# A change to a kernel

A Trainium2 kernel in raw Bass. Each change is traced through the code before it is run; then its result is given, and at the end why.

## The inputs

From the reference program:

~~~python
kernel_name = 'mk_seq_postln_d1_jaxref_r8_9f6494'
_drawn_inputs = setup_inputs
def setup_inputs(seed: int=0):
    np.random.seed(seed)
    _w = jnp.asarray
    def _L0_attn_setup():
        import jax, jax.numpy as jnp
        import numpy as np
        import math
        DIM = 128
        NUM_HEADS = 16
        HEAD_DIM = DIM // NUM_HEADS
        BATCH = 4
        SEQ = 512
        def _feature_map(x, R):
            x = x / math.sqrt(HEAD_DIM)
            proj = jnp.einsum('bhnd,dm->bhnm', x, R)
            sq_norm = jnp.sum(x * x, axis=-1, keepdims=True)
            return jnp.exp(proj - 0.5 * sq_norm)
        key = jax.random.key(seed)
        ks = jax.random.split(key, 10)
        s = 1.0 / math.sqrt(DIM)
        return {'x': jax.random.normal(ks[0], (BATCH, SEQ, DIM), dtype=jnp.float32), 'Wq': jax.random.normal(ks[1], (DIM, DIM), dtype=jnp.float32) * s, 'bq': jax.random.normal(ks[2], (DIM,), dtype=jnp.float32) * 0.01, 'Wk': jax.random.normal(ks[3], (DIM, DIM), dtype=jnp.float32) * s, 'bk': jax.random.normal(ks[4], (DIM,), dtype=jnp.float32) * 0.01, 'Wv': jax.random.normal(ks[5], (DIM, DIM), dtype=jnp.float32) * s, 'bv': jax.random.normal(ks[6], (DIM,), dtype=jnp.float32) * 0.01, 'Wo': jax.random.normal(ks[7], (DIM, DIM), dtype=jnp.float32) * s, 'bo': jax.random.normal(ks[8], (DIM,), dtype=jnp.float32) * 0.01, 'R': jax.random.normal(ks[9], (HEAD_DIM, HEAD_DIM), dtype=jnp.float32) * 0.4}
    _L0_attn_in = _L0_attn_setup()
    def _L0_ffn_setup():
        import jax, jax.numpy as jnp
        import numpy as np
        E, H, I, K = (8, 128, 256, 2)
        B, S = (4, 256)
        key = jax.random.key(seed)
        k1, k2, k3, k4 = jax.random.split(key, 4)
        x = jax.random.normal(k1, (B, S, H), dtype=jnp.float32)
        router_w = jax.random.uniform(k2, (E, H), dtype=jnp.float32, minval=-1.0, maxval=1.0) / np.sqrt(H).astype(np.float32)
        w13 = jax.random.normal(k3, (E, H, 2 * I), dtype=jnp.float32) * 0.02
        w2 = jax.random.normal(k4, (E, I, H), dtype=jnp.float32) * 0.02
        return {'x': x, 'router_w': router_w, 'w13': w13, 'w2': w2}
    _L0_ffn_in = _L0_ffn_setup()
    _d = {'L0_attn_x': _L0_attn_in['x'], 'L0_attn_Wq': _L0_attn_in['Wq'], 'L0_attn_bq': _L0_attn_in['bq'], 'L0_attn_Wk': _L0_attn_in['Wk'], 'L0_attn_bk': _L0_attn_in['bk'], 'L0_attn_Wv': _L0_attn_in['Wv'], 'L0_attn_bv': _L0_attn_in['bv'], 'L0_attn_Wo': _L0_attn_in['Wo'], 'L0_attn_bo': _L0_attn_in['bo'], 'L0_attn_R': _L0_attn_in['R'], 'L0_ffn_router_w': _L0_ffn_in['router_w'], 'L0_ffn_w13': _L0_ffn_in['w13'], 'L0_ffn_w2': _L0_ffn_in['w2']}
    _x0 = _d['L0_attn_x']
    _d['L0_attn_x'] = jax.random.normal(jax.random.fold_in(jax.random.key(seed), 1), (32, 256, 128), dtype=_x0.dtype)
    del _x0
    return _d
def setup_inputs(seed=0):
    import zlib
    import numpy as np
    out = dict(_drawn_inputs(seed))
    spreads = {}
    factors = {'L0_attn_bq': 8.0,
     'L0_attn_bk': 8.0,
     'L0_attn_bo': 8.0,
     'L0_ffn_router_w': 8.0,
     'L0_ffn_w13': 8.0,
     'L0_ffn_w2': 8.0}
    for name, (base, spread) in spreads.items():
        noise = np.random.default_rng([zlib.crc32(name.encode()), seed]).standard_normal(out[name].shape)
        drawn = base * np.exp(spread * noise) if base else spread * noise
        out[name] = jnp.asarray(drawn.astype(out[name].dtype))
    for name, factor in factors.items():
        out[name] = (out[name] * factor).astype(out[name].dtype)
    return out
~~~

## The kernel

This version passes the check below. Parts that the changes do not touch are left out, as marked.

~~~python
from contextlib import ExitStack
import numpy as np
import concourse.bass as bass
from concourse import mybir
ALU = mybir.AluOpType
ACT = mybir.ActivationFunctionType
F32 = mybir.dt.float32
F32R = mybir.dt.float32r
BF16 = mybir.dt.bfloat16
U32 = mybir.dt.uint32
I32 = mybir.dt.int32
AX_X = mybir.AxisListType.X
P = 128
DIM = 128
HEADS = 16
HEAD_DIM = DIM // HEADS
BATCHES, SEQ = 32, 256
TOKENS = BATCHES * SEQ
EXPERTS = 8
INNER = 256
TOP_K = 2
LN_EPS = 1e-5
GT = 4
GROUPS = TOKENS // (GT * P)
TILES = TOKENS // P
HALVES = 2
HALF_GROUPS = GROUPS // HALVES
CONSTANTS = 10
PAYLOAD = 4
ROW = DIM + PAYLOAD
CHOICES = TOP_K * TOKENS
HALF_CHOICES = CHOICES // HALVES
UNROLL = 12
BLOCKS = -(-(HALF_CHOICES // P + EXPERTS - 1) // UNROLL) * UNROLL
REGION = TOKENS // HALVES + P
HALF_ROWS = EXPERTS * REGION + UNROLL * P
FILLS = HALVES * (EXPERTS + UNROLL)
TURNS = HALVES * BLOCKS // UNROLL
LEAD = 4
HALF_PAIRS = HALF_GROUPS // 2
QUADS = HALF_GROUPS // 4
FIRST_PAIRS = TURNS // 2 + 1
def moe_kernel(nc, x, weights_fold, weights_rest, w13, w2, out):
    with ExitStack() as ctx:
        def sb(name, shape, dt=F32):
            return ctx.enter_context(nc.sbuf_tensor(name, shape, dt))
        def bank(name, shape, dt=F32):
            return ctx.enter_context(nc.psum_tensor(name, shape, dt))
        def sem(name):
            return ctx.enter_context(nc.semaphore(name))
        sorted_rows = nc.dram_tensor("sorted_rows", [HALVES * HALF_ROWS, ROW], F32, kind="Internal").ap()
        expert_out = nc.dram_tensor("expert_out", [CHOICES + FILLS * P, DIM], F32, kind="Internal").ap()
# ... lines 53 to 69 left out
        before = sb("before", [P, P], BF16)
# ... lines 71 to 86 left out
        x_all = sb("x_all", [P, TILES, DIM])
# ... lines 88 to 143 left out
        pair_in = sb("pair_in", [P, 4, 2, TOP_K, 2 * DIM])
        stats2 = sb("stats2", [P, 4, GT, 6])
        meanvar2 = sb("meanvar2", [P, 4, GT, 2])
        var_eps2 = sb("var_eps2", [P, 4, GT])
        rstd2 = sb("rstd2", [P, 4, GT])
        shift2 = sb("shift2", [P, 4, GT])
        B = [bank(f"bank{n}", [P, 512]) for n in range(8)]
# ... lines 151 to 158 left out
        pair_loaded = [sem(f"pair_loaded{b}") for b in range(4)]
        out_stored = sem("out_stored")
# ... lines 161 to 174 left out
        f_add, f_stat, f_mv, f_eps, f_rstd, f_shift, f_fin = (sem(n) for n in ("f_add", "f_stat", "f_mv", "f_eps", "f_rstd", "f_shift", "f_fin"))
        x_tok = x.rearrange("(n h) (p t) d -> n p h t d", n=GROUPS, h=2, t=2)
        def x_group(n):
            return x_all[:, n * GT:(n + 1) * GT, :].rearrange("p (h t) d -> p h t d", h=2)
        def live(g):
            return not isinstance(g, int) or 0 <= g < GROUPS
        def first(g):
            return isinstance(g, int) and g == 0
        def bc(ap, axis, shape):
            return ap.unsqueeze(axis).to_broadcast(shape)
        def constants_stand(eng):
            eng.wait_ge(c_dve, CONSTANTS)
        def known(eng, value):
            return value if isinstance(value, int) else eng.compute_val(value)
        def stage_a_turns(eng, turn):
            def straight(lo, hi, h):
                for i in range(lo, hi):
                    turn(i, h, i % 2)
            def pairs(lo, hi, h):
                with eng.Fori(lo, hi, 2) as i:
                    turn(i, h, lo % 2)
                    turn(i + 1, h, (lo + 1) % 2)
# ... lines 197 to 203 left out
        def _(sp):
# ... lines 205 to 218 left out
            def load_groups(lo, hi):
                with sp.Fori(lo, hi) as n:
                    group = x_tok[bass.ds(n, 1)].rearrange("n p h t d -> (n p) h t d")
                    constants_stand(sp)
                    sp.wait_ge(pe_xT, n)
                    sp.dma_start(x_in_v, group).then_inc(xg_in, 16)
            def fill(h):
                sp.wait_ge(fill_ready, h + 1)
                for s in scattered:
                    sp.wait_ge(s, (h + 1) * (16 * HALF_CHOICES // P // 2))
                starts = nc.values_load_multi_w_load_instructions(
                    fill_at[0:1, h, :], (mybir.EngineType.SP,), min_val=0, max_val=HALVES * HALF_ROWS - P,
                    skip_runtime_bounds_check_because="a region has a block's rows to spare")[1]
                for e in range(EXPERTS):
                    sp.dma_start(sorted_rows[bass.ds(starts[e], P), :], fill_rows[:, h * EXPERTS + e, :]
                                 ).then_inc(filled[h], 16)
            load_groups(3, 5)
            sp.wait_ge(fill_rows_ready, 1)
            for h in range(HALVES):
                lo = h * HALF_ROWS + EXPERTS * REGION
                dst = sorted_rows[lo:lo + UNROLL * P, :].rearrange("(u p) r -> p u r", p=P)
                sp.dma_start(dst, fill_rows[:, HALVES * EXPERTS + h * UNROLL:HALVES * EXPERTS + (h + 1) * UNROLL, :]
                             ).then_inc(dummy_out, 16)
            load_groups(5, GROUPS)
            fill(0)
            def load_turn(i):
                rows = nc.values_load_multi_w_load_instructions(
                    blk_row[0:1, bass.ds(i * UNROLL, UNROLL)], (mybir.EngineType.SP,),
                    min_val=0, max_val=HALVES * HALF_ROWS - P,
                    skip_runtime_bounds_check_because="a block lies in its expert's region or among the stand-ins")[1]
                for u in range(UNROLL):
                    if not (isinstance(i, int) and i == 0):
                        weighted = known(sp, (i - 1) * UNROLL + u + 1)
                        constants_stand(sp)
                        sp.wait_ge(d_yw, weighted)
                    sp.dma_start(blk_in[:, u, :], sorted_rows[bass.ds(rows[u], P), :]).then_inc(blk_loaded[u], 16)
            sp.wait_ge(dummy_out, 16 * HALVES)
            sp.wait_ge(table_ready, 1)
            sp.wait_ge(filled[0], 16 * EXPERTS)
            load_turn(0)
            with sp.Fori(1, 3) as i:
                load_turn(i)
            fill(1)
            with sp.Fori(3, TURNS // 2) as i:
                load_turn(i)
            sp.wait_ge(table_ready, 2)
            sp.wait_ge(filled[1], 16 * EXPERTS)
            load_turn(TURNS // 2)
            pair = expert_out[0:CHOICES, :].rearrange("(n h p t) d -> n p h (t d)", n=GROUPS, h=2, p=P)
            def load_pair(b, g, again):
                if again is not None:
                    read = known(sp, again)
                    constants_stand(sp)
                    sp.wait_ge(f_add, read)
                src = pair[g] if isinstance(g, int) else \
                    pair[bass.ds(g, 1)].rearrange("n p h e -> (n p) h e")
                sp.dma_start(pair_in[:, b, :, :, :].rearrange("p h a b -> p h (a b)"), src
                             ).then_inc(pair_loaded[b], 16)
            load_turn(FIRST_PAIRS)
            for u in range(UNROLL):
                sp.wait_ge(blk_stored[u], 16 * (TURNS // 2))
            load_pair(0, 0, None)
            load_pair(1, 1, None)
            with sp.Fori(1, HALF_PAIRS) as m:
                load_turn(FIRST_PAIRS + m)
                load_pair(0, 2 * m, 2 * m - 1)
                load_pair(1, 2 * m + 1, 2 * m)
            load_turn(TURNS - 1)
            for u in range(UNROLL):
                sp.wait_ge(blk_stored[u], 16 * TURNS)
            sp.wait_ge(f_add, HALF_GROUPS)
            with sp.Fori(QUADS, 2 * QUADS) as q:
                for b in range(4):
                    load_pair(b, 4 * q + b, 4 * q + b - 3)
            sp.wait_ge(out_stored, 16 * GROUPS)
        @block.gpsimd
        def _(pool):
            nc.gpsimd.memset(ident[:, :], 0.0).then_inc(c_pool, 1)
            nc.gpsimd.memset(before[:, :], 1.0).then_inc(c_pool, 1)
# ... lines 298 to 324 left out
            def turn(i, h, par):
                c, d = i - 2, i - 3
                def scatter(t, k):
                    pool.indirect_dma_start(
                        out=sorted_rows[:, :],
                        out_offset=bass.IndirectOffsetOnAxis(
                            ap=slots[:, 1 - par, t, k:k + 1], axis=0),
                        in_=rows_now[:, 1 - par, t, :],
                        in_offset=None).then_inc(scattered[1 - par], 16)
                if live(c):
                    pool.wait_ge(dv_eps, c + 1)
# ... lines 336 to 342 left out
                        scatter(t, 0)
                        scatter(t, 1)
            pool.wait_ge(c_dve, CONSTANTS)
            stage_a_turns(pool, turn)
            def inverse_std(b, g, again):
                if again is not None:
                    pool.wait_ge(f_fin, again)
                pool.wait_ge(f_eps, g + 1)
                nc.gpsimd.tensor_tensor(rstd2[:, b, :], var_eps2[:, b, :], minus_half[:, :],
                                        ALU.pow).then_inc(f_rstd, 1)
            def store_turn(i, m=None):
                for u in range(UNROLL):
                    if m is not None and u in (4, 8):
                        b = u // 4 - 1
                        inverse_std(b, 2 * m + b, None if isinstance(m, int) and m == 0 else 2 * m + b - 1)
                    read = known(pool, i * 2 + (1 if u < UNROLL // 2 else 2))
                    weighted = known(pool, i * UNROLL + u + 1)
                    constants_stand(pool)
                    pool.wait_ge(d_pay, read)
                    pool.wait_ge(d_yw, weighted)
                    pool.indirect_dma_start(
                        out=expert_out[:, :],
                        out_offset=bass.IndirectOffsetOnAxis(ap=blk_dst[:, u:u + 1], axis=0),
                        in_=blk_out[:, u, :], in_offset=None).then_inc(blk_stored[u], 16)
            with pool.Fori(0, FIRST_PAIRS) as i:
                store_turn(i)
# ... lines 369 to 371 left out
            store_turn(TURNS - 1)
            pool.wait_ge(f_fin, HALF_GROUPS)
            with pool.Fori(QUADS, 2 * QUADS) as q:
                for b in range(4):
                    inverse_std(b, 4 * q + b, 4 * q + b - 3)
        @block.scalar
        def _(act):
            act.wait_ge(c_pe, 2)
            nc.scalar.activation(wqrT[:, :], B[0][:, 0:P], ACT.Copy).then_inc(c_act, 1)
            nc.scalar.activation(wkrT[:, :], B[1][:, 0:P], ACT.Copy).then_inc(c_act, 1)
            nc.scalar.activation(bqr[:, :], B[0][:, P:P + 1], ACT.Copy).then_inc(c_act, 1)
            nc.scalar.activation(bkr[:, :], B[1][:, P:P + 1], ACT.Copy).then_inc(c_act, 1)
            act.wait_ge(rest_in, 16)
            nc.scalar.activation(router_s[:, :], router_in, ACT.Copy, scale=2.0).then_inc(c_act, 1)
            act.wait_ge(c_act, 5)
            def round_weights(experts):
                for e in experts:
                    nc.scalar.activation(w13_hi[:, e, :], w13_s[:, e, :], ACT.Copy, scale=2.0).then_inc(w13_h, 1)
            def turn(i, h, par):
                n, a, b, c = i + 1, i, i - 1, i - 2
                if live(a):
                    act.wait_ge(pe_q, a + 1)
                    nc.scalar.activation(q_sq[:, :], B[1][:, :], ACT.Square, bias=bq_s[:, :]).then_inc(ac_q2, 1)
                if live(b):
                    act.wait_ge(pe_kT, b + 1)
                    nc.scalar.activation(k_tok[:, :, :], B[3][:, :].rearrange("p (t d) -> p t d", t=GT),
                                         ACT.Copy).then_inc(ac_kT, 1)
                if live(a):
                    act.wait_ge(pe_k, a + 1)
                    nc.scalar.activation(k_sq[:, :], B[2][:, :], ACT.Square, bias=bk_s[:, :]).then_inc(ac_k2, 1)
                if live(c):
                    act.wait_ge(dv_shift, c + 1)
                    if not (isinstance(c, int) and c < 2):
                        act.wait_ge(scattered[par], (c - par) * (8 * TOP_K * GT))
                    for t in range(GT):
                        st = nc.scalar.activation(rows_now[:, par, t, 0:DIM], resid[:, t, :], ACT.Identity,
                                                  bias=shift[:, t:t + 1], scale=rstd[:, t:t + 1])
                    st.then_inc(ac_rows, 1)
                if live(a):
                    act.wait_ge(pe_fq, a + 1)
                    if not first(a):
                        act.wait_ge(pe_att, a)
                    nc.scalar.activation(q_feat[:, :], B[1][:, :], ACT.Exp, bias=bqr[:, :]).then_inc(ac_fq, 1)
                if live(c):
                    act.wait_ge(pe_x2T, c + 1)
                    nc.scalar.activation(x2T[:, :, :], B[6][:, :].rearrange("p (t d) -> p t d", t=GT),
                                         ACT.Copy).then_inc(ac_x2T, 1)
                if live(a):
                    act.wait_ge(pe_fk, a + 1)
                    nc.scalar.activation(k_feat[:, :], B[2][:, :], ACT.Exp, bias=bkr[:, :]).then_inc(ac_fk, 1)
                if live(b):
                    act.wait_ge(pe_attT, b + 1)
                    nc.scalar.activation(attnT[:, :, :], B[4][:, :].rearrange("p (t d) -> p t d", t=GT),
                                         ACT.Copy).then_inc(ac_attT, 1)
                if live(n):
                    act.wait_ge(pe_xT, n + 1)
                    nc.scalar.activation(xT[:, :], B[0][:, :], ACT.Copy).then_inc(ac_xT, 1)
                if live(c):
                    act.wait_ge(dv_gap, c + 1)
                    nc.scalar.activation(exp8[:, :, :], gap8[:, :, :], ACT.Exp).then_inc(ac_exp8, 1)
                if isinstance(i, int) and 0 <= i < 4:
                    act.wait_ge(w13_in, 16)
                    round_weights(range(i * EXPERTS // 4, (i + 1) * EXPERTS // 4))
            stage_a_turns(act, turn)
            def silu(j, u):
                act.wait_ge(d_h, j + 1)
                nc.scalar.activation(silu_g[:, u % 2, :], B[u % 2][:, 0:INNER], ACT.Silu).then_inc(d_silu, 1)
            def hidden_out(j, u):
                act.wait_ge(d_hT, j + 1)
                nc.scalar.activation(hiddenT[:, u % 2, :], B[2 + u % 2][:, 0:INNER], ACT.Copy).then_inc(d_hTc, 1)
            def round_x(j, u):
                act.wait_ge(d_xT, j + 1)
                nc.scalar.activation(blk_xT_hi[:, u % 2, :], B[4 + u % 2][:, 0:P], ACT.Copy).then_inc(d_xTh, 1)
            out_v = out.rearrange("(n h) (p t) d -> n p h t d", n=GROUPS, h=2, t=2)
            def finish(b, g):
                shifted = known(act, g + 1)
                constants_stand(act)
                act.wait_ge(f_shift, shifted)
                mine = x_all[:, bass.ds(g * GT, GT), :]
                for t in range(GT):
                    st = nc.scalar.activation(mine[:, t, :], mine[:, t, :], ACT.Identity,
                                              bias=shift2[:, b, t:t + 1], scale=rstd2[:, b, t:t + 1])
                st.then_inc(f_fin, 1)
                act.wait_ge(f_fin, g + 1)
                dst = out_v[g] if isinstance(g, int) else out_v[bass.ds(g, 1)].rearrange("n p h t d -> (n p) h t d")
                act.dma_start(dst, mine.rearrange("p (h t) d -> p h t d", h=2)).then_inc(out_stored, 16)
            def expert_turn(i, start, end, m=None):
                if start:
                    round_x(0, 0)
                    round_x(1, 1)
                for u in range(UNROLL):
                    j = i * UNROLL + u
                    silu(j, u)
                    if not (end and u >= UNROLL - 2):
                        round_x(j + 2, u)
                    if not (start and u == 0):
                        hidden_out(j - 1, (u - 1) % 2)
                    if m is not None and u in (UNROLL - 3, UNROLL - 1):
                        which = (u - UNROLL + 3) // 2
                        finish(which, 2 * m + which)
            expert_turn(0, True, False)
            with act.Fori(1, FIRST_PAIRS) as i:
                expert_turn(i, False, False)
            expert_turn(FIRST_PAIRS, False, False, 0)
            with act.Fori(1, HALF_PAIRS) as m:
                expert_turn(m + FIRST_PAIRS, False, False, m)
            expert_turn(TURNS - 1, False, True)
            hidden_out(TURNS * UNROLL - 1, 1)
            with act.Fori(QUADS, 2 * QUADS) as q:
                for b in range(4):
                    finish(b, 4 * q + b)
        @block.vector
        def _(dve):
            dve.wait_ge(c_pool, 8)
            hm = head_mask[:, :, :].rearrange("p h d -> p (h d)")
            nc.vector.tensor_scalar(neg_half_sum[:, :], hm, -0.5 / HEAD_DIM, None, ALU.mult).then_inc(c_dve, 1)
            nc.vector.tensor_copy(iota_e[:, :], iota_ei[:, :]).then_inc(c_dve, 1)
            nc.vector.tensor_copy(tok2_f[:, :], tok2_i[:, :]).then_inc(c_dve, 1)
            nc.vector.tensor_copy(region_f[:, :, :], region_i[:, :, :]).then_inc(c_dve, 1)
            nc.vector.tensor_copy(blk_f[:, :], blk_i[:, :]).then_inc(c_dve, 1)
            nc.vector.tensor_copy(blk_row_f[:, :, :], blk_row_i[:, :, :]).then_inc(c_dve, 1)
            nc.vector.tensor_copy(place[:, 0, GT, :], region_i[:, 0, :]).then_inc(c_dve, 1)
            nc.vector.tensor_copy(place[:, HALF_GROUPS + 1, GT, :], region_i[:, 1, :]).then_inc(c_dve, 1)
            nc.vector.tensor_copy(kv_den[:, 0, DIM:DIM + HEADS], head_mask[:, :, 0]).then_inc(c_dve, 1)
            nc.vector.tensor_copy(kv_den[:, 1, DIM:DIM + HEADS], head_mask[:, :, 0]).then_inc(c_dve, 1)
# ... lines 497 to 514 left out
            def turn(i, h, par):
                a, b, c, d = i, i - 1, i - 2, i - 3
                if live(c):
# ... lines 518 to 520 left out
                    else:
                        dve.wait_ge(x_in_b, 16 * (GROUPS - 3))
                    nc.vector.tensor_tensor(resid[:, :, :], B[5][:, :].rearrange("p (t d) -> p t d", t=GT),
                                            x_all[:, bass.ds(c * GT, GT), :], ALU.add).then_inc(dv_res, 1)
                    dve.wait_ge(dv_res, c + 1)
                    for t in range(GT):
                        st = nc.vector.bn_stats(stats[:, t, :], resid[:, t, :])
                    st.then_inc(dv_stat, 1)
                    constants_stand(dve)
                    dve.wait_ge(dv_stat, c + 1)
                    for t in range(GT):
                        st = nc.vector.bn_aggr(meanvar[:, t, :], stats[:, t, :])
                    st.then_inc(dv_mv, 1)
                    dve.wait_ge(dv_mv, c + 1)
                    nc.vector.tensor_scalar(var_eps[:, :], meanvar[:, :, 1], 4.0, 4.0 * LN_EPS,
                                            ALU.mult, ALU.add).then_inc(dv_eps, 1)
                if live(d):
                    dve.wait_ge(pe_place, d + 1)
                    nc.vector.tensor_tensor(
                        place[:, bass.ds(d + h + 1, 1), :, :].rearrange("p a t e -> p (a t) e"),
                        B[7][:, 64:64 + (GT + 1) * EXPERTS].rearrange("p (t e) -> p t e", e=EXPERTS),
                        place[:, bass.ds(d + h, 1), GT, :].to_broadcast([P, GT + 1, EXPERTS]),
                        ALU.add).then_inc(dv_place, 1)
                    dve.wait_ge(dv_place, d + 1)
                    nc.vector.tensor_tensor(
# ... lines 546 to 549 left out
                    with nc.allow_low_precision(reason="row numbers are whole and below 2**24"):
                        nc.vector.tensor_reduce(
                            slots[:, 1 - par, :, :].rearrange("p t k -> p k t"),
                            picked[:, :, :, :], AX_X, ALU.add).then_inc(dv_slot, 1)
                if live(c):
                    dve.wait_ge(pl_rstd, c + 1)
# ... lines 556 to 582 left out
                if live(c):
# ... lines 584 to 608 left out
                    dve.wait_ge(dv_wd, c + 1)
                    nc.vector.tensor_tensor(wden2[:, :], wden[:, :], exp8[:, :, 1], ALU.add).then_inc(dv_wd2, 1)
                    pay = rows_now[:, par, :, :]
                    nc.vector.tensor_copy(pay[:, :, DIM:DIM + 1], tok2_f[:, bass.ds(c * GT, GT)].unsqueeze(2))
# ... lines 613 to 616 left out
                    nc.vector.scalar_tensor_tensor(pay[:, :, DIM + 3:DIM + 4], exp8[:, :, 1:2], -1.0,
                                                   pay[:, :, DIM + 2:DIM + 3], ALU.add, ALU.mult).then_inc(dv_pay, 1)
                if isinstance(i, int) and i == GROUPS:
                    table_counts(0)
# ... lines 621 to 627 left out
            def table_counts(h):
# ... lines 629 to 632 left out
                dve.wait_ge(tb, n + 1)
                nc.vector.tensor_scalar(count_i[:, :], count_f[:, :], float(P - 1), None, ALU.add).then_inc(tb, 1)
                dve.wait_ge(tb, n + 2)
                nc.vector.tensor_scalar(nblk_i[:, :], count_i[:, :], P.bit_length() - 1, None,
# ... lines 637 to 640 left out
                nc.vector.tensor_tensor_scan(end_f[:, :], ones8[:, :], nblk_f[:, :], 0.0,
                                             ALU.mult, ALU.add).then_inc(tb, 1)
                nc.vector.tensor_scalar(skip_f[:, :], nblk_f[:, :], -float(P), float(REGION),
                                        ALU.mult, ALU.add).then_inc(tb, 1)
            def table_blocks(h):
                n = 9 * h
                dve.wait_ge(tb, n + 6)
                shape = [P, BLOCKS, EXPERTS]
                nc.vector.tensor_tensor(past[:, :, :], bc(end_f[:, :], 1, shape), bc(blk_f[:, :], 2, shape),
                                        ALU.is_le).then_inc(tb, 1)
                dve.wait_ge(tb, n + 7)
                nc.vector.tensor_tensor(past_skip[:, :, :], past[:, :, :], bc(skip_f[:, :], 1, shape),
                                        ALU.mult).then_inc(tb, 1)
                mine = slice(h * BLOCKS, (h + 1) * BLOCKS)
                nc.vector.tensor_reduce(blk_expert[:, mine], past[:, :, :], AX_X, ALU.add)
                dve.wait_ge(tb, n + 8)
                nc.vector.tensor_reduce(blk_skip[:, :], past_skip[:, :, :], AX_X, ALU.add).then_inc(tb, 1)
                dve.wait_ge(tb, n + 9)
                nc.vector.tensor_scalar(blk_expert_i[:, LEAD + h * BLOCKS:LEAD + (h + 1) * BLOCKS], blk_expert[:, mine], float(EXPERTS - 1), None, ALU.min)
                nc.vector.tensor_tensor(blk_row[:, mine], blk_skip[:, :], blk_row_f[:, h, :],
                                        ALU.add).then_inc(table_ready, 1)
            stage_a_turns(dve, turn)
            def xT_copy(j, u):
                dve.wait_ge(d_xTh, j + 1)
                nc.vector.tensor_tensor(blk_xT_lo[:, u % 2, :], B[4 + u % 2][:, 0:P],
                                        blk_xT_hi[:, u % 2, :].bitcast(F32), ALU.subtract).then_inc(d_xTc, 1)
            def gate_up(j, u):
                dve.wait_ge(d_silu, j + 1)
                nc.vector.tensor_tensor(hidden[:, u % 2, :], silu_g[:, u % 2, :], B[u % 2][:, INNER:2 * INNER],
                                        ALU.mult).then_inc(d_mul, 1)
            def weigh(j, u, again):
                dve.wait_ge(d_y, j + 1)
                if again is not None:
                    dve.wait_ge(blk_stored[u], again)
                nc.vector.scalar_tensor_tensor(blk_out[:, u, :], B[6 + u % 2][:, 0:DIM], blk_w[:, u:u + 1],
                                               blk_in[:, u, 0:DIM], ALU.mult, ALU.add).then_inc(d_yw, 1)
            def payload(i, part, start):
                s = slice(part * UNROLL // 2, (part + 1) * UNROLL // 2)
                for u in range(s.start, s.stop):
                    dve.wait_ge(blk_loaded[u], 16 * (i + 1))
                    if not start:
                        dve.wait_ge(blk_stored[u], 16 * i)
                nc.vector.tensor_tensor(is_second[:, s], blk_in[:, s, DIM + 1],
                                        blk_expert[:, bass.ds(i * UNROLL + s.start, UNROLL // 2)],
                                        ALU.is_equal).then_inc(d_chain, 1)
                dve.wait_ge(d_chain, (i * 2 + part) * 2 + 1)
                nc.vector.tensor_tensor(w_diff[:, s], is_second[:, s], blk_in[:, s, DIM + 3],
                                        ALU.mult).then_inc(d_chain, 1)
                nc.vector.tensor_tensor(blk_dst[:, s], is_second[:, s], blk_in[:, s, DIM], ALU.add)
                dve.wait_ge(d_chain, (i * 2 + part) * 2 + 2)
                nc.vector.tensor_tensor(blk_w[:, s], w_diff[:, s], blk_in[:, s, DIM + 2],
                                        ALU.add).then_inc(d_pay, 1)
            def pair_sum(b, g, loads):
                dve.wait_ge(pair_loaded[b], 16 * loads)
                pr = pair_in[:, b, :, :, :].rearrange("p h t (k d) -> p (h t) k d", k=TOP_K)
                nc.vector.tensor_tensor(x_all[:, bass.ds(g * GT, GT), :], pr[:, :, 0, :], pr[:, :, 1, :],
                                        ALU.add).then_inc(f_add, 1)
            def pair_stats(b, g):
                added = known(dve, g + 1)
                mine = x_all[:, bass.ds(g * GT, GT), :]
                constants_stand(dve)
                dve.wait_ge(f_add, added)
                for t in range(GT):
                    st = nc.vector.bn_stats(stats2[:, b, t, :], mine[:, t, :])
                st.then_inc(f_stat, 1)
            def pair_var(b, g):
                measured = known(dve, g + 1)
                constants_stand(dve)
                dve.wait_ge(f_stat, measured)
                for t in range(GT):
                    st = nc.vector.bn_aggr(meanvar2[:, b, t, :], stats2[:, b, t, :])
                st.then_inc(f_mv, 1)
                dve.wait_ge(f_mv, g + 1)
                nc.vector.tensor_scalar(var_eps2[:, b, :], meanvar2[:, b, :, 1], LN_EPS, None,
                                        ALU.add).then_inc(f_eps, 1)
            def pair_shift(b, g):
                dve.wait_ge(f_rstd, g + 1)
                nc.vector.scalar_tensor_tensor(shift2[:, b, :], meanvar2[:, b, :, 0], -1.0, rstd2[:, b, :],
                                               ALU.mult, ALU.mult).then_inc(f_shift, 1)
            def expert_turn(i, start, end, m=None):
                if start:
                    xT_copy(0, 0)
                    xT_copy(1, 1)
                for u in range(UNROLL):
                    j = i * UNROLL + u
                    gate_up(j, u)
                    if not (end and u >= UNROLL - 2):
                        xT_copy(j + 2, u)
                    if not (start and u < 2):
                        su = (u - 2) % UNROLL
                        again = None if (start or (u < 2 and isinstance(i, int) and i == 1)) else \
                            (16 * i if u >= 2 else 16 * (i - 1))
                        if su == 0:
                            dve.wait_ge(d_pay, 2 * i + 1)
                        elif su == UNROLL // 2:
                            dve.wait_ge(d_pay, 2 * i + 2)
                        weigh(j - 2, su, again)
                    if u == 1:
                        payload(i, 0, start)
                    if u == 1 + UNROLL // 2:
                        payload(i, 1, start)
                    if u == 3 and isinstance(i, int) and i == 1:
                        table_counts(1)
                    if u == 5 and isinstance(i, int) and i == 1:
                        table_blocks(1)
                    if m is not None:
                        b = 0 if u < 4 else 1
                        g = 2 * m + b
                        if u in (1, 4):
                            pair_sum(b, g, m + 1)
                        if u in (2, 5):
                            pair_stats(b, g)
                        if u in (3, 6):
                            pair_var(b, g)
                        if u in (8, 10):
                            b = (u - 8) // 2
                            pair_shift(b, 2 * m + b)
            expert_turn(0, True, False)
            expert_turn(1, False, False)
            with dve.Fori(2, FIRST_PAIRS) as i:
                expert_turn(i, False, False)
            expert_turn(FIRST_PAIRS, False, False, 0)
            with dve.Fori(1, HALF_PAIRS) as m:
                expert_turn(m + FIRST_PAIRS, False, False, m)
            expert_turn(TURNS - 1, False, True)
            weigh(TURNS * UNROLL - 2, UNROLL - 2, 16 * (TURNS - 1))
            weigh(TURNS * UNROLL - 1, UNROLL - 1, 16 * (TURNS - 1))
            def quad_turn(q, start):
                for b in range(4):
                    g = 4 * q + b
                    pair_sum(b, g, HALF_PAIRS + q - QUADS + 1 if b < 2 else q - QUADS + 1)
                    pair_stats(b, g)
                    if not (start and b == 0):
                        pair_shift((b - 1) % 4, g - 1)
                    pair_var(b, g)
            quad_turn(QUADS, True)
            with dve.Fori(QUADS + 1, 2 * QUADS) as q:
                quad_turn(q, False)
            pair_shift(3, GROUPS - 1)
        @block.tensor
        def _(pe):
            pe.wait_ge(c_dve, 11)
            nc.tensor.matmul(B[0][:, 0:P], wq_s[:, :], blk_r[:, :], start=True, stop=True)
            nc.tensor.matmul(B[0][:, P:P + 1], blk_r[:, :], bq_s[:, :], start=True, stop=True).then_inc(c_pe, 1)
            nc.tensor.matmul(B[1][:, 0:P], wk_s[:, :], blk_r[:, :], start=True, stop=True)
            nc.tensor.matmul(B[1][:, P:P + 1], blk_r[:, :], bk_s[:, :], start=True, stop=True).then_inc(c_pe, 1)
            pe.wait_ge(c_act, 5)
            pe.wait_ge(c_dve, 17)
            def turn(i, h, par):
                n, a, b, c, d = i + 1, i, i - 1, i - 2, i - 3
                if live(a):
                    pe.wait_ge(ac_xT, a + 1)
                    if not first(a):
                        pe.wait_ge(ac_fq, a)
                    nc.tensor.matmul(B[1][:, :], wqT_s[:, :], xT[:, :], start=True, stop=True).then_inc(pe_q, 1)
                if live(b):
                    pe.wait_ge(ac_fk, b + 1)
# ... lines 798 to 814 left out
                if live(a):
                    if not first(a):
                        pe.wait_ge(ac_fk, a)
                    nc.tensor.matmul(B[2][:, :], wkT_s[:, :], xT[:, :], start=True, stop=True).then_inc(pe_k, 1)
                if live(b):
                    pe.wait_ge(ac_kT, b + 1)
# ... lines 821 to 826 left out
                if live(a):
                    pe.wait_ge(ac_q2, a + 1)
                    nc.tensor.matmul(B[1][:, :], wqrT[:, :], xT[:, :], start=True, stop=False)
                    nc.tensor.matmul(B[1][:, :], neg_half_sum[:, :], q_sq[:, :], start=False, stop=True).then_inc(pe_fq, 1)
                    for t in range(GT):
                        mm = nc.tensor.matmul(B[0][:, t * P:(t + 1) * P], xT[:, t * P:(t + 1) * P], wvT_s[:, :],
# ... lines 833 to 851 left out
                if live(a):
                    pe.wait_ge(ac_k2, a + 1)
                    nc.tensor.matmul(B[2][:, :], wkrT[:, :], xT[:, :], start=True, stop=False)
                    nc.tensor.matmul(B[2][:, :], neg_half_sum[:, :], k_sq[:, :], start=False, stop=True).then_inc(pe_fk, 1)
                if live(b):
                    pe.wait_ge(dv_att, b + 1)
# ... lines 858 to 884 left out
            def experts_of(lo, count):
                return nc.values_load_multi_w_load_instructions(
                    blk_expert_i[0:1, bass.ds(lo + LEAD, count)], (mybir.EngineType.PE,),
                    min_val=0, max_val=EXPERTS - 1,
                    skip_runtime_bounds_check_because="the table holds a count of experts, at most the last")[1]
            def xT_blk(i, u, start):
                j = i * UNROLL + u
                pe.wait_ge(blk_loaded[u], 16 * (i + 1))
                if not start:
                    pe.wait_ge(d_xTc, j - 1)
                nc.tensor.transpose(B[4 + u % 2][:, 0:P], blk_in[:, u, 0:DIM], ident[:, :]).then_inc(d_xT, 1)
            def up(j, u, e, start):
                pe.wait_ge(d_xTc, j + 1)
                if not start:
                    pe.wait_ge(d_mul, j - 1)
                parts = [(blk_xT_hi, w13_hi), (blk_xT_hi, w13_lo), (blk_xT_lo, w13_hi)]
                for n, (rows, weights) in enumerate(parts):
                    mm = nc.tensor.matmul(B[u % 2][:, :], rows[:, u % 2, :],
                                          weights[:, bass.ds(e, 1), :].rearrange("p a i -> p (a i)"),
                                          start=(n == 0), stop=(n == 2))
                mm.then_inc(d_h, 1)
            def hidT(j, u, start):
                pe.wait_ge(d_mul, j + 1)
                if not start:
                    pe.wait_ge(d_hTc, j - 1)
                for c in range(2):
                    mm = nc.tensor.transpose(B[2 + u % 2][:, c * P:(c + 1) * P], hidden[:, u % 2, c * P:(c + 1) * P],
                                             ident[:, :])
                mm.then_inc(d_hT, 1)
            def down(j, u, e, start):
                pe.wait_ge(d_hTc, j + 1)
                if not start:
                    pe.wait_ge(d_yw, j - 1)
                for c in range(2):
                    mm = nc.tensor.matmul(B[6 + u % 2][:, 0:DIM], hiddenT[:, u % 2, c * P:(c + 1) * P],
                                          w2_s[:, bass.ds(e, 1), c, :].rearrange("p a d -> p (a d)"),
                                          start=(c == 0), stop=(c == 1))
                mm.then_inc(d_y, 1)
            def expert_turn(i, start, end):
                if start:
                    es = dict(zip(range(UNROLL), experts_of(0, UNROLL)))
                    xT_blk(0, 0, True)
                    xT_blk(0, 1, True)
                else:
                    es = dict(zip(range(-LEAD, UNROLL), experts_of(i * UNROLL - LEAD, LEAD + UNROLL)))
                for u in range(UNROLL):
                    j = i * UNROLL + u
                    up(j, u, es[u], start and u < 2)
                    if u < UNROLL - 2:
                        xT_blk(i, u + 2, False)
                    elif not end:
                        xT_blk(i + 1, u + 2 - UNROLL, False)
                    if not (start and u == 0):
                        hidT(j - 1, u + 1, start and u < 3)
                    if not (start and u < 2):
                        down(j - 2, u, es[u - 2], start and u < 4)
# ... lines 941 to 955 left out
def kernel(**inputs):
# ... lines 957 to 977 left out
    for name, a in laid.items():
        a = _np.ascontiguousarray(a)
        arrays[f"in_{name}"] = a
        args.append(nc.dram_tensor(f"in_{name}", a.shape, _mybir.dt.from_np(a.dtype), kind="ExternalInput").ap())
    args.append(nc.dram_tensor("out_0", (BATCHES, SEQ, DIM), _mybir.dt.float32, kind="ExternalOutput").ap())
# ... lines 983 to 986 left out
~~~

## The check

Each version is built for the chip and then run in the instruction-level simulator with its race detector on. The run must end, and the outputs must be finite and agree with the reference within bounds. A version can fail by a data race, a semaphore race, a deadlock, NaN or inf, wrong values, a read of memory that it has not written, or a refusal by the build. The simulator fills memory that was never written with NaN and refuses most reads of bytes that still belong to an earlier tile.

## Change 1, to the kernel above

~~~diff
--- before.py
+++ after.py
@@ -352,8 +352,8 @@
                                         ALU.pow).then_inc(f_rstd, 1)
             def store_turn(i, m=None):
                 for u in range(UNROLL):
-                    if m is not None and u in (4, 8):
-                        b = u // 4 - 1
+                    if m is not None and u in (4, 10):
+                        b = u // 10
                         inverse_std(b, 2 * m + b, None if isinstance(m, int) and m == 0 else 2 * m + b - 1)
                     read = known(pool, i * 2 + (1 if u < UNROLL // 2 else 2))
                     weighted = known(pool, i * UNROLL + u + 1)
@@ -443,19 +443,20 @@
                 act.wait_ge(d_xT, j + 1)
                 nc.scalar.activation(blk_xT_hi[:, u % 2, :], B[4 + u % 2][:, 0:P], ACT.Copy).then_inc(d_xTh, 1)
             out_v = out.rearrange("(n h) (p t) d -> n p h t d", n=GROUPS, h=2, t=2)
-            def finish(b, g):
-                shifted = known(act, g + 1)
-                constants_stand(act)
-                act.wait_ge(f_shift, shifted)
+            def finish_tile(b, g, t):
+                if t == 0:
+                    shifted = known(act, g + 1)
+                    constants_stand(act)
+                    act.wait_ge(f_shift, shifted)
                 mine = x_all[:, bass.ds(g * GT, GT), :]
-                for t in range(GT):
-                    st = nc.scalar.activation(mine[:, t, :], mine[:, t, :], ACT.Identity,
-                                              bias=shift2[:, b, t:t + 1], scale=rstd2[:, b, t:t + 1])
-                st.then_inc(f_fin, 1)
-                act.wait_ge(f_fin, g + 1)
-                dst = out_v[g] if isinstance(g, int) else out_v[bass.ds(g, 1)].rearrange("n p h t d -> (n p) h t d")
-                act.dma_start(dst, mine.rearrange("p (h t) d -> p h t d", h=2)).then_inc(out_stored, 16)
-            def expert_turn(i, start, end, m=None):
+                st = nc.scalar.activation(mine[:, t, :], mine[:, t, :], ACT.Identity,
+                                          bias=shift2[:, b, t:t + 1], scale=rstd2[:, b, t:t + 1])
+                if t == GT - 1:
+                    st.then_inc(f_fin, 1)
+                    act.wait_ge(f_fin, g + 1)
+                    dst = out_v[g] if isinstance(g, int) else out_v[bass.ds(g, 1)].rearrange("n p h t d -> (n p) h t d")
+                    act.dma_start(dst, mine.rearrange("p (h t) d -> p h t d", h=2)).then_inc(out_stored, 16)
+            def expert_turn(i, start, end, m=None, late=None):
                 if start:
                     round_x(0, 0)
                     round_x(1, 1)
@@ -466,20 +467,22 @@
                         round_x(j + 2, u)
                     if not (start and u == 0):
                         hidden_out(j - 1, (u - 1) % 2)
-                    if m is not None and u in (UNROLL - 3, UNROLL - 1):
-                        which = (u - UNROLL + 3) // 2
-                        finish(which, 2 * m + which)
+                    if m is not None and u >= 8:
+                        finish_tile(0, 2 * m, u - 8)
+                    if late is not None and 3 <= u < 7:
+                        finish_tile(1, late, u - 3)
             expert_turn(0, True, False)
             with act.Fori(1, FIRST_PAIRS) as i:
                 expert_turn(i, False, False)
             expert_turn(FIRST_PAIRS, False, False, 0)
             with act.Fori(1, HALF_PAIRS) as m:
-                expert_turn(m + FIRST_PAIRS, False, False, m)
-            expert_turn(TURNS - 1, False, True)
+                expert_turn(m + FIRST_PAIRS, False, False, m, 2 * m - 1)
+            expert_turn(TURNS - 1, False, True, None, HALF_GROUPS - 1)
             hidden_out(TURNS * UNROLL - 1, 1)
             with act.Fori(QUADS, 2 * QUADS) as q:
                 for b in range(4):
-                    finish(b, 4 * q + b)
+                    for t in range(GT):
+                        finish_tile(b, 4 * q + b, t)
         @block.vector
         def _(dve):
             dve.wait_ge(c_pool, 8)
@@ -690,19 +693,24 @@
                 dve.wait_ge(d_chain, (i * 2 + part) * 2 + 2)
                 nc.vector.tensor_tensor(blk_w[:, s], w_diff[:, s], blk_in[:, s, DIM + 2],
                                         ALU.add).then_inc(d_pay, 1)
-            def pair_sum(b, g, loads):
-                dve.wait_ge(pair_loaded[b], 16 * loads)
-                pr = pair_in[:, b, :, :, :].rearrange("p h t (k d) -> p (h t) k d", k=TOP_K)
-                nc.vector.tensor_tensor(x_all[:, bass.ds(g * GT, GT), :], pr[:, :, 0, :], pr[:, :, 1, :],
-                                        ALU.add).then_inc(f_add, 1)
-            def pair_stats(b, g):
-                added = known(dve, g + 1)
-                mine = x_all[:, bass.ds(g * GT, GT), :]
-                constants_stand(dve)
-                dve.wait_ge(f_add, added)
-                for t in range(GT):
-                    st = nc.vector.bn_stats(stats2[:, b, t, :], mine[:, t, :])
-                st.then_inc(f_stat, 1)
+            def pair_sum(b, g, loads, half):
+                if half == 0:
+                    dve.wait_ge(pair_loaded[b], 16 * loads)
+                pr = pair_in[:, b, half, :, :].rearrange("p t (k d) -> p t k d", k=TOP_K)
+                st = nc.vector.tensor_tensor(x_all[:, bass.ds(g * GT + 2 * half, 2), :],
+                                             pr[:, :, 0, :], pr[:, :, 1, :], ALU.add)
+                if half == 1:
+                    st.then_inc(f_add, 1)
+            def pair_stats(b, g, half):
+                if half == 0:
+                    added = known(dve, g + 1)
+                    constants_stand(dve)
+                    dve.wait_ge(f_add, added)
+                mine = x_all[:, bass.ds(g * GT + 2 * half, 2), :]
+                for t in range(2):
+                    st = nc.vector.bn_stats(stats2[:, b, 2 * half + t, :], mine[:, t, :])
+                if half == 1:
+                    st.then_inc(f_stat, 1)
             def pair_var(b, g):
                 measured = known(dve, g + 1)
                 constants_stand(dve)
@@ -717,7 +725,7 @@
                 dve.wait_ge(f_rstd, g + 1)
                 nc.vector.scalar_tensor_tensor(shift2[:, b, :], meanvar2[:, b, :, 0], -1.0, rstd2[:, b, :],
                                                ALU.mult, ALU.mult).then_inc(f_shift, 1)
-            def expert_turn(i, start, end, m=None):
+            def expert_turn(i, start, end, m=None, late=None):
                 if start:
                     xT_copy(0, 0)
                     xT_copy(1, 1)
@@ -744,32 +752,40 @@
                     if u == 5 and isinstance(i, int) and i == 1:
                         table_blocks(1)
                     if m is not None:
-                        b = 0 if u < 4 else 1
-                        g = 2 * m + b
-                        if u in (1, 4):
-                            pair_sum(b, g, m + 1)
-                        if u in (2, 5):
-                            pair_stats(b, g)
-                        if u in (3, 6):
-                            pair_var(b, g)
-                        if u in (8, 10):
-                            b = (u - 8) // 2
-                            pair_shift(b, 2 * m + b)
+                        g = 2 * m
+                        if u in (0, 2):
+                            pair_sum(0, g, m + 1, u // 2)
+                        if u in (3, 4):
+                            pair_stats(0, g, u - 3)
+                        if u == 5:
+                            pair_var(0, g)
+                        if u in (6, 8):
+                            pair_sum(1, g + 1, m + 1, u // 2 - 3)
+                        if u in (9, 10):
+                            pair_stats(1, g + 1, u - 9)
+                        if u == 11:
+                            pair_var(1, g + 1)
+                        if u == 7:
+                            pair_shift(0, g)
+                    if late is not None and u == 2:
+                        pair_shift(1, late)
             expert_turn(0, True, False)
             expert_turn(1, False, False)
             with dve.Fori(2, FIRST_PAIRS) as i:
                 expert_turn(i, False, False)
             expert_turn(FIRST_PAIRS, False, False, 0)
             with dve.Fori(1, HALF_PAIRS) as m:
-                expert_turn(m + FIRST_PAIRS, False, False, m)
-            expert_turn(TURNS - 1, False, True)
+                expert_turn(m + FIRST_PAIRS, False, False, m, 2 * m - 1)
+            expert_turn(TURNS - 1, False, True, None, HALF_GROUPS - 1)
             weigh(TURNS * UNROLL - 2, UNROLL - 2, 16 * (TURNS - 1))
             weigh(TURNS * UNROLL - 1, UNROLL - 1, 16 * (TURNS - 1))
             def quad_turn(q, start):
                 for b in range(4):
                     g = 4 * q + b
-                    pair_sum(b, g, HALF_PAIRS + q - QUADS + 1 if b < 2 else q - QUADS + 1)
-                    pair_stats(b, g)
+                    for half in range(2):
+                        pair_sum(b, g, HALF_PAIRS + q - QUADS + 1 if b < 2 else q - QUADS + 1, half)
+                    for half in range(2):
+                        pair_stats(b, g, half)
                     if not (start and b == 0):
                         pair_shift((b - 1) % 4, g - 1)
                     pair_var(b, g)
~~~

### Trace

1. The diff, in its order.
- Pool `store_turn`: the second `inverse_std` moves from u = 8 to u = 10, with `b = u // 10`. It touches `rstd2`, `f_fin`, `f_eps`, `f_rstd`.
- Activation `finish` becomes `finish_tile(b, g, t)`, one tile per call. It touches `x_all`, `shift2`, `rstd2`, `f_shift`, `f_fin`, `out_stored`.
- Activation `expert_turn`: group 2m at u = 8..11, group `late` at u = 3..6 of the next turn. The quad loop calls four tiles per group.
- Vector `pair_sum` and `pair_stats` are split in halves. They touch `pair_in`, `x_all`, `stats2`, `pair_loaded`, `f_add`, `f_stat`.
- Vector `expert_turn` has a new schedule: sums of buffer 0 at u = 0, 2, stats 3, 4, variance 5, shift 7; sums of buffer 1 at 6, 8, stats 9, 10, variance 11; its shift at u = 2 of the next turn.
- Vector `quad_turn` calls both halves in a row.

2. Constants. TOKENS = 8192, GROUPS = 16, HALF_GROUPS = 8, HALF_PAIRS = 4, QUADS = 2. HALF_CHOICES / P = 64, so BLOCKS = ceil(71/12)*12 = 72, TURNS = 12, FIRST_PAIRS = 7. The paired turns are i = 7..10 for m = 0..3, and turn 11 is the last.

3. Pool hunk. u = 4 gives b = 0 and u = 10 gives b = 1, so the slots are right. `again` is 2m - 1 for b = 0 and 2m for b = 1. Rewriting `rstd2[:, 0]` for group 2m needs group 2m - 2 finished, `f_fin` = 2m - 1; rewriting slot 1 needs group 2m - 1 finished, `f_fin` = 2m. Both counts fit. Can the move block Pool? At turn 7, u = 10, it needs `f_eps` >= 2, which Vector gives at u = 11; by then Vector has run `weigh` only up to su = 9, whose store Pool has already passed. No cycle arises there. The Pool lines that call `store_turn` with `m` are left out (369 to 371), so their arguments are not judged.

4. Activation hunk. `finish_tile(0, 2m, ...)` at u = 8 waits `f_shift` >= 2m + 1, which Vector gives at u = 7. Group 2m + 1 is finished at u = 3..6 of the next turn, waiting `f_shift` >= 2m + 2, given at that turn's u = 2. `f_fin` rises at t = 3 only, in group order 0, 1, 2, ... The last one is `late` = 7 in turn 11, so `f_fin` reaches 8 = HALF_GROUPS before the quads. The counts close.

5. Vector halves. `bass.ds(g * GT + 2 * half, 2)` covers tiles 4g, 4g+1 and then 4g+2, 4g+3, matching `pair_in[:, b, half]` of shape [P, 2, 256] viewed as [P, 2, 2, 128]. The old view put (h t) in the same order. `f_add` rises once per group, on the second half. The load wait sits only on half 0, but one DMA fills both halves, so it covers half 1. Both operands start at partition 0. Shapes and legality hold.

6. The shift of group 2m + 1 at u = 2 of the next turn reads `meanvar2[:, 1]`. In turns 8 to 10 the next write there is `pair_var(1, ...)` at u = 11 of that turn, later on the same engine. For turn 8, u = 2 waits `f_rstd` >= 2, from Pool in turn 7 at u = 10, whose `f_fin` wait is `again` = 0. This closes.

7. The move of the first sum from u = 1 to u = 0. Is its load already issued by then? In the first paired turn, i = 7, m = 0, Vector at u = 0 runs `gate_up(84, 0)`, `xT_copy(86, 0)`, then `weigh(j - 2, su, again)` with j = 84 and su = 10: block 82, leaving `d_yw` at 83. Then comes `pair_sum(0, 0, 1, 0)`, which waits `pair_loaded[0]` >= 16.

8. Who increments `pair_loaded[0]`? Only `load_pair(0, ...)` on SP. Its first call stands after `load_turn(FIRST_PAIRS)` and after `sp.wait_ge(blk_stored[u], 16 * (TURNS // 2))`. Inside `load_turn(7)`, each u waits `d_yw` >= (7 - 1) * 12 + u + 1. For u = 10 that is 83, met. For u = 11 it is 84.

9. Who takes `d_yw` to 84? Only `weigh(83, 11, ...)`. With j = 85 and su = (1 - 2) % 12 = 11, that call stands in Vector turn 7 at u = 1, after the u = 0 body. Vector's instructions are held in one strict FIFO queue per the Trainium skill on PSUM, "Engine vs sequencer instructions", so the u = 1 `weigh` cannot pass the blocked u = 0 sum.

10. The ring is therefore: Vector u = 0 waits `pair_loaded[0]` >= 16; SP has not issued that DMA because it stands at `d_yw` >= 84; `d_yw` = 84 needs Vector u = 1. Could an earlier load fill the count? `load_pair` has no call before this one, so `pair_loaded[0]` is 0. Could another engine raise `d_yw`? In the printed code only `weigh` does.

11. Check against the old order: at u = 1 the body runs `weigh(83)` first and the `if m is not None` block after it, so `d_yw` = 84 came before the wait on `pair_loaded[0]`. SP then issued block 95, met the `blk_stored` waits at 96 (six turns of stores, done by Pool), and loaded the pair. The old position u = 1 was the earliest that works.

12. The same ring would recur at m = 1: Vector turn 8, u = 0 leaves `d_yw` = 95 and waits `pair_loaded[0]` >= 32, while SP in `load_turn(8)`, u = 11, waits 96. The run never gets that far.

13. Buffer 1: its sum at u = 6 waits `pair_loaded[1]`, whose load waits `f_add` >= 2m, reached in the turn before at u = 8. That one is fine, as are the quads: `load_pair(2, 10, 9 - 1)` waits `f_add` >= 8, and `load_pair(3, 11, 8)` waits 8, both reached before.

14. Weighing. The halves, slots and counts for `f_fin`, `f_rstd` and `f_shift` close on the printed lines. No new data access is executed before turn 7, where the first new instruction on Vector is the blocked wait. The cycle uses only fixed counts, so it holds on every schedule. The forecast is a hang at Vector's first `pair_sum`, with SP stopped before the last block load of turn 7.

Verdict before the run: it deadlocks (chance of passing: 2 in 100).

### Result

The version deadlocked.

~~~text
DeadlockException: Deadlock detected!
simulate(): machine quiescent with 20 timeline(s) still parked — deadlock:
  core 0 I-1642: parked on SemWait { wait: SyncWait { sync_type: semaphore, id: 208, ant_name: Some("d_yw"), wait_mode: sem_ge_reg, wait_value: None, wait_reg: Some("Pool_tmp_1636") }, receive_overhead_ns: 8 }
  core 0 I-2466: parked on SemWait { wait: SyncWait { sync_type: semaphore, id: 201, ant_name: Some("d_hT"), wait_mode: sem_ge_imm, wait_value: Some(86), wait_reg: None }, receive_overhead_ns: 8 }
  core 0 I-4259: parked on SemWait { wait: SyncWait { sync_type: semaphore, id: 139, ant_name: Some("pair_loaded0"), wait_mode: sem_ge_imm, wait_value: Some(16), wait_reg: None }, receive_overhead_ns: 7 }
[cut]
~~~

## Trying a fix

Step 9 found it: Vector's `I-4259`, parked on `pair_loaded0` at 16, is the u = 0 `pair_sum`; Pool's `I-1642` lacks `d_yw`, and Activation's `I-2466` needs `gate_up(85)` for `d_hT` 86. SP's line is cut. The first half must follow `weigh` at u = 1.

~~~diff
--- before.py
+++ after.py
@@ -754,6 +754,6 @@
                     if m is not None:
                         g = 2 * m
-                        if u in (0, 2):
-                            pair_sum(0, g, m + 1, u // 2)
+                        if u in (1, 2):
+                            pair_sum(0, g, m + 1, u - 1)
                         if u in (3, 4):
                             pair_stats(0, g, u - 3)
~~~

At u = 1 `weigh(83)` precedes the sum, so `d_yw` reaches 84, SP finishes turn 7's block loads and issues the pair loads; 96 comes likewise in turn 8. The halves remain 0 and 1, and `f_add` still rises at u = 2. Buffer 1, variance and shift keep positions whose waits close. The remaining risk is a hidden fault in the later finish, or in Pool's left-out calls; it looks small. Chance of passing: 90 in 100.

The patched version passed the check.

The run confirms that the first half sum at u = 1 meets its load and that the remaining schedule completes; the patched version was not run on a chip. The patch cures the fault by breaking the ring and adds no wait. It gives up the earlier start at u = 0 for that half, while the halves and the other new positions stay. No other printed place needs mending.

## Why change 1 failed

The deciding rule comes from the code: each engine meets its waits in program order, so a wait must not stand before an increment on the same engine without which its own signal cannot be sent. Before the change, only the order inside the u = 1 body, with `weigh` ahead of the sum, protected these lines. The Trainium skill's page "Debugging Trainium Hangs" lists unsatisfiable waits as a cause, and this ring holds on every schedule, so a chip would hang too (not run).

The trace in hindsight. The forecast of a hang was right. Steps 7 to 10 decided it, and step 11's comparison with the old order holds.

Step 13 is false where it writes "`load_pair(2, 10, 9 - 1)` waits `f_add` >= 8": with q = 2 and b = 2 the code gives 4 * 2 + 2 - 3 = 7. Nothing depends on it, since `sp.wait_ge(f_add, HALF_GROUPS)` stands before.

Step 6's "`again` = 0" rested on left-out Pool lines; a plain integer m = 0 would give `None`. Beyond the build's acceptance of the shapes, the deadlocked run does not test steps 3 to 6, since Vector stops at its first new wait. The patched version passes with the lines of those steps unchanged, as a whole and not hunk by hunk.

To carry over. When a consumer's wait on a DMA moves earlier in an engine's loop, compare the count that engine has already posted with the counts the issuing engine must pass before it issues that DMA, in every turn that uses it.
